# A change to a kernel

A Trainium2 kernel in raw Bass. Each change is traced through the code before it is run; then its result is given, and at the end why.

## The inputs

From the reference program:

~~~python
kernel_name = 'mk_xattn_seq_d1_seqx_r2_80a393'
~~~

The reference program's inputs, by name, type and shape:

~~~text
x: float32 [16, 512, 512]
ctx_1024: float32 [16, 512, 512]
L0_xattn_Wq: float32 [512, 512]
L0_xattn_bq: float32 [512]
L0_xattn_Wk: float32 [512, 512]
L0_xattn_bk: float32 [512]
L0_xattn_Wv: float32 [512, 512]
L0_xattn_bv: float32 [512]
L0_xattn_Wo: float32 [512, 512]
L0_xattn_bo: float32 [512]
L0_xattn_ln1_g: float32 [512]
L0_xattn_ln1_b: float32 [512]
L0_xattn_W1: float32 [512, 2048]
L0_xattn_b1: float32 [2048]
L0_xattn_W2: float32 [2048, 512]
L0_xattn_b2: float32 [512]
L0_xattn_ln2_g: float32 [512]
L0_xattn_ln2_b: float32 [512]
~~~

## The kernel

This version passes the check below. Parts that the changes do not touch are left out, as marked.

~~~python
import numpy as np
import concourse.bass as bass
from concourse import mybir
from contextlib import ExitStack
F32 = mybir.dt.float32
F32R = mybir.dt.float32r
BF16 = mybir.dt.bfloat16
U32 = mybir.dt.uint32
F16 = mybir.dt.float16
ALU = mybir.AluOpType
ACT = mybir.ActivationFunctionType
AX_X = mybir.AxisListType.X
P = 128
HEADS = 16
MASKED = -1e30
LN_EPS = 1e-5
PROB_BITS = 10
NORM_BOUND = 24.0
HALF_TOP = 16384.0
SUM_TOP = 8192.0
BACK = 2
class Item:
    def __init__(self, n):
        self.n, self.parity = n, n % 2
def due(window, slot, slots, items, first, span=1):
    for back in range(BACK + 1):
        k = slot + slots * back - first
        if 0 <= k < span and 0 <= window - back < items:
            yield Item(window - back), k
def after_first(steps):
    return [(item, k) for item, k in steps if item.n]
def wait_for(eng, sem, per, item, c):
    if per * item.n + c > 0:
        eng.wait_ge(sem, per * item.n + c)
def side_by_side(first, second, start, pace):
    at = 0
    for _ in first:
        at += 1
        if at > start and (at - start) % pace == 0:
            next(second)
    for _ in second:
        pass
class Bounds:
    def __init__(self, nc, stack, w1, w2, b1, g1, be1):
        def sb(name, shape, dt=F32):
            return stack.enter_context(nc.sbuf_tensor(name, shape, dt))
        def sem(name):
            return stack.enter_context(nc.semaphore(name))
        self.w1, self.w2 = (w.rearrange("r (c n) -> (r c) n", n=512) for w in (w1, w2))
        self.pairs = w2.shape[0] // (2 * P)
        self.mixed_w2 = nc.dram_tensor("mixed_w2", [P, self.pairs, 7, 256], F32, kind="Internal").ap()
# ... lines 52 to 58 left out
        self.part = sb("scan_part", [P, 1])
        self.top = sb("scan_top", [P, 4])
        self.value = sb("scale_value", [P, 4])
        self.power = sb("scale_power", [P, 4])
        self.scale = sb("scale", [P, 4])
        self.evac = sb("scale_evac", [P, 4])
        self.less = sb("scale_less", [P, 1])
        self.rows = nc.dram_tensor("scan_rows", [P, 4], F32, kind="Internal").ap()
# ... lines 67 to 69 left out
        self.mixed = sem("w2_mixed")
        self.mix_stored = sem("w2_mix_stored")
# ... lines 72 to 75 left out
        self.ready = sem("scales_ready")
    def tiles(self, step):
        w, k = (self.w2, step) if step < self.pairs else (self.w1, step - self.pairs)
        return [w[(2 * k + n) * P:(2 * k + n + 1) * P, :] for n in (1, 0)]
    def column(self, step):
        return 1 if step < self.pairs else 0
def attention(nc, stack, xT, cT, weights, biases, ctx_rows, stored, load_first, load_vectors, bounds):
    B, D, S = xT.shape
    KT = D // P
    GROUPS = HEADS // 4
    HD = D // HEADS
    QT = S // P
    VW = 3 * HD + 2
    SLOTS = 12 * GROUPS
    SCALE = float(HD) ** -0.5
    PROB_BIAS = PROB_BITS * float(np.log(2.0))
    assert D == S == 512 and HD == 32 and B % 2 == 0 and B > BACK
    CTX_LOAD = 14
    CTX_SPLIT = 24
    X_LOAD = 28
    X_SPLIT = 37
    LIN = 32
    OUT = LIN + 4
    MAX_AT = LIN + 25
    ROW_AT = MAX_AT + 11
    ST_AT = ROW_AT + 6
    PV_AT = ST_AT + 3
    UNITS = [("v", 0), ("v", 1), ("k", 0), ("q", 0), ("v", 2), ("k", 1), ("q", 1), ("v", 3),
             ("k", 2), ("q", 2), ("k", 3), ("q", 3)]
    KQ_INDEX = {u: n for n, u in enumerate(u for u in UNITS if u[0] != "v")}
    GROUP_READY = {t: OUT + 4 * UNITS.index(("q", t)) + 1 for t in range(GROUPS)}
    FIRST_LOADS = LIN + 4 * UNITS.index(("v", QT - 1)) + 5 - SLOTS
    VECTOR_LOADS = GROUP_READY[GROUPS - 1] - SLOTS + 1
    SCAN_LOAD = 42
    SCAN_LOOK = SLOTS + 2
    MIX = SLOTS - 2
    MIX_STORE = SLOTS + 11
    SCANS = 2
    MAX_UNITS = [(0, (0, 1, 2, 3)), (1, (0, 1)), (1, (2, 3)), (2, (0,)), (2, (1,)), (2, (2,)), (2, (3,)),
                 (3, (0,)), (3, (1,)), (3, (2,)), (3, (3,))]
    NMAX = len(MAX_UNITS)
    ST_UNITS = [((0, 0),), ((1, 0), (3, 3 * P)), ((2, 0),)]
    ST_WIDTH = [4 * P, 4 * P, 2 * P]
    FIRST = ("v", "c", "k", "q")
    FIRST_SPLITS = {at: [(w, j) for j in range(KT)] for w, at in (("k", LIN + 1), ("q", LIN + 5))}
    FIRST_TURN = [("v", j // 2) if j % 2 == 0 else ("c", j // 2) for j in range(2 * KT)]
    SHARED_MOVES = 2
    NCHUNK = 2 * KT
    CONSTS = 5 + 6 + 3 + 2
    RAW = KT
    PROBS = 4
    def sem(name):
        return stack.enter_context(nc.semaphore(name))
    with ExitStack() as held:
        def sb(name, shape, dt):
            return held.enter_context(nc.sbuf_tensor(name, shape, dt))
        with ExitStack() as place:
            place.enter_context(nc.sbuf_tensor("first_at", [P, 4, KT, S], F32))
            first = place.enter_context(nc.sbuf_tensor("first", [P, len(FIRST), KT, S], F32))
# ... lines 135 to 139 left out
        W = {w: sb(f"w{w}", [P, 2, KT, D], F32R) for w in "vkq"}
        raw = sb("raw", [P, RAW, D], F32)
        V = sb("V", [P, 2, QT, HEADS, VW], BF16)
# ... lines 143 to 148 left out
        onorm = sb("onorm", [P, 2, QT, 4, HD], F32)
        bias = {"k": sb("bk", [P, GROUPS], F32), "q": sb("bq", [P, GROUPS], F32)}
# ... lines 151 to 155 left out
        lin_ps = held.enter_context(nc.psum_tensor("lin_ps", [P, 2, 512], F32))
        max_ps = held.enter_context(nc.psum_tensor("max_ps", [P, 2, 512], F32))
        st_ps = held.enter_context(nc.psum_tensor("st_ps", [P, 2, 512], F32))
        o_ps = held.enter_context(nc.psum_tensor("o_ps", [P, 2, 512], F32))
# ... lines 160 to 184 left out
    o_out = sem("o_out")
    def chunk_of(kind, j):
        return {"c": 3 * KT, "x": 4 * KT}[kind] + j
    firsts = {"v": W["v"], "c": acts["c"], "k": W["k"], "q": W["q"]}
    def first_tile(kind):
        return FIRST.index(kind)
    def first_split(chunks, split_chunk):
        for kind, j in chunks:
            g = first_tile(kind)
            n = FIRST_TURN.index((kind, j)) if kind in "vc" else g * KT + j
            split_chunk(n, first_loaded[g * KT + j], first[:, g, j, :], firsts[kind][:, :, j, :])
    def heads_moves(t):
        for part in range(3):
            for i in range(4):
                four = stage[32 * i:32 * i + 32, t % 2, :, :, :].rearrange("p a b n -> p (a b) n")
                pick = (four[:, 0:3:2, :], four[:, 1:3, :], four[:, 0:4:3, :])[part]
                yield heads[32 * part:32 * part + 32, t, :, i, :].bitcast(F32), pick.bitcast(F32)
    def sync(sp):
        sources = {"v": weights["v"], "c": cT[0], "k": weights["k"], "q": weights["q"]}
        for kind, j in FIRST_TURN + [(k, j) for k in "kq" for j in range(KT)]:
# ... lines 205 to 215 left out
        for src, at in bounds.small_at:
            sp.dma_start(bounds.small[:, at], src).then_inc(bounds.small_loaded, 16)
        def source(a, item, j):
            return a[item.n, j * P:(j + 1) * P, :]
        for window in range(B + BACK):
            for s in range(SLOTS):
                for item, _ in due(window, s, SLOTS, B, SCAN_LOAD):
                    for n, src in enumerate(bounds.tiles(item.n)):
                        wait_for(sp, lo_done, NCHUNK, item, chunk_of("x", n) + 1)
                        sp.dma_start(raw[:, n, :], src).then_inc(raw_loaded[n], 16)
                for item, _ in due(window, s, SLOTS, B, MIX_STORE):
                    if item.n < bounds.pairs:
                        blocks = raw[:, :, :].rearrange("p i (h n) -> p (i h) n", n=256)
                        wait_for(sp, bounds.mixed, 5, item, 5)
                        for at, src in ((slice(0, 2), blocks[:, 0:4:3, :]), (slice(2, 4), blocks[:, 1:3, :]),
                                        (slice(4, 7), blocks[:, 4:7, :])):
                            sp.dma_start(bounds.mixed_w2[:, item.n, at, :], src).then_inc(bounds.mix_stored, 16)
                if (window, s) == (B, SCAN_LOOK - SLOTS + 2):
# ... lines 234 to 236 left out
                    sp.dma_start(raw[:, 0, :], bounds.rows.rearrange("p c -> (p c)").rearrange("(a n) -> a n", a=1)
                                 .to_broadcast([P, 4 * P])).then_inc(bounds.gathered, 16)
                for t in range(GROUPS):
                    for item, _ in due(window, s, SLOTS, B, GROUP_READY[t]):
                        wait_for(sp, lin_out, len(UNITS), item, UNITS.index(("q", t)) + 1)
                        wait_for(sp, st_done, SLOTS, item, 12 * t + 12 - SLOTS)
                        for n, (dst, src) in enumerate(heads_moves(t)):
                            if item.n == 0 and t < SHARED_MOVES and n % 2:
                                continue
                            sp.dma_start(dst, src).then_inc(heads_loaded[t], 16)
                if (window, s) == (B, FIRST_LOADS):
                    sp.wait_ge(lin_step, SLOTS * (B - 1) + 4 * UNITS.index(("v", QT - 1)) + 4)
                    for i in range(2):
                        sp.wait_ge(stored[i], 32 * GROUPS // 2)
                    load_first(sp)
                if (window, s) == (B, VECTOR_LOADS):
                    sp.wait_ge(lin_step, SLOTS * B)
                    load_vectors(sp)
                for j in range(KT):
                    for item, _ in after_first(due(window, s, SLOTS, B, CTX_LOAD + j)):
# ... lines 257 to 260 left out
                        if item.n <= bounds.pairs:
                            wait_for(sp, bounds.mix_stored, 48, item, 0)
                        sp.dma_start(raw[:, j, :], src).then_inc(raw_loaded[j], 16)
                    for item, _ in after_first(due(window, s, SLOTS, B, X_LOAD + 2 * j)):
                        src = source(xT, item, j)
                        wait_for(sp, lo_done, NCHUNK, item, chunk_of("c", j) + 1)
                        sp.dma_start(raw[:, j, :], src).then_inc(raw_loaded[j], 16)
                for t in range(GROUPS):
                    for item, _ in due(window, s, SLOTS, B, PV_AT + 12 * t + 14):
# ... lines 270 to 285 left out
    def gpsimd(pool):
# ... lines 287 to 309 left out
        for window in range(B + BACK):
            for s in range(SLOTS):
                for item, k in due(window, s, SLOTS, B, ST_AT, SLOTS):
# ... lines 313 to 315 left out
                    pool.tensor_tensor(prob_lo[:, k % 4, 0:w], probs[:, k % PROBS, 0:w],
                                       prob_hi[:, k % 4, 0:w], ALU.subtract).then_inc(pl_done, 1)
                for n, (out, in0, op, in1) in enumerate(((4, 0, ALU.add, 1), (5, 2, ALU.add, 3), (6, 1, ALU.add, 2),
                                                         (0, 0, ALU.subtract, 2), (3, 3, ALU.subtract, 1))):
                    for item, _ in due(window, s, SLOTS, B, MIX + 3 * n):
                        if item.n >= bounds.pairs:
                            continue
                        block = raw[:, :, :].rearrange("p i (h n) -> p (i h) n", n=256)
# ... lines 324 to 334 left out
    def scalar(act):
        def split(item, kind, j):
            wait_for(act, raw_loaded[j], 48 if j < SCANS else 32, item, 16 if kind == "x" else 0)
            act.activation(acts[kind][:, 0, j, :], raw[:, j, :], ACT.Copy).then_inc(hi_done, 1)
        def split_first(n, loaded, src, parts):
            act.wait_ge(loaded, 16)
            act.activation(parts[:, 0, :], src, ACT.Copy).then_inc(hi_done, 1)
        first_split(FIRST_TURN, split_first)
        for window in range(B + BACK):
            for s in range(SLOTS):
# ... lines 345 to 373 left out
                for j in range(KT):
                    for item, _ in after_first(due(window, s, SLOTS, B, CTX_SPLIT + 2 * j)):
                        wait_for(act, lin_step, SLOTS, item, 4 * UNITS.index(("k", 3)) + j + 1 - SLOTS)
                        split(item, "c", j)
                    for item, _ in due(window, s, SLOTS, B, X_SPLIT + 2 * j):
                        wait_for(act, lin_step, SLOTS, item, 4 * UNITS.index(("q", 3)) + j + 1 - SLOTS)
                        split(item, "x", j)
                for item, k in due(window, s, SLOTS, B, ST_AT, SLOTS):
# ... lines 382 to 391 left out
    def vector(dve):
        def split(item, kind, j):
            wait_for(dve, hi_done, NCHUNK, item, chunk_of(kind, j) + 1)
            dve.tensor_tensor(acts[kind][:, 1, j, :], raw[:, j, :], acts[kind][:, 0, j, :], ALU.subtract
                              ).then_inc(lo_done, 1)
        def split_first(n, loaded, src, parts):
            dve.wait_ge(hi_done, n + 1)
            dve.tensor_tensor(parts[:, 1, :], src, parts[:, 0, :], ALU.subtract).then_inc(lo_done, 1)
# ... lines 400 to 429 left out
        for window in range(B + BACK):
            for s in range(SLOTS):
# ... lines 432 to 438 left out
                for item, _ in due(window, s, SLOTS, B, SCAN_LOOK):
# ... lines 440 to 447 left out
                    top = bounds.top[:, bounds.column(item.n):bounds.column(item.n) + 1]
                    dve.tensor_tensor(top, top, bounds.part[:, :], ALU.max).then_inc(bounds.kept, 1)
                if (window, s) == (B, SCAN_LOOK - SLOTS + 10):
                    dve.wait_ge(bounds.gathered, 16)
# ... lines 452 to 580 left out
        def maximum_scores(window, s):
            for t in range(GROUPS):
                for item, k in due(window, s, SLOTS, B, MAX_AT + 12 * t, 12):
                    if k < NMAX:
                        scores_for_max(item, t, k)
# ... lines 586 to 618 left out
        def masks(window, s, opens):
            for item, k in due(window, s, SLOTS, B, ST_AT, SLOTS):
                unit = ST_UNITS[k % 3]
                tiles = st_ps[:, k % 2, :].rearrange("p (c n) -> p c n", n=P)[:, 0:KT:unit[-1][1] // P or KT, :]
                if opens:
                    wait_for(pe, exp_done, SLOTS, item, k + 1 - 2)
                last = pe.matmul(tiles, identb[:, :], mask_k[:, 0:len(unit), :] if k % 3 else mask_k0[:, :, :],
                                 start=opens, stop=not opens, skip_group_check=True)
                if not opens:
                    last.then_inc(st_done, 1)
        for window in range(B + BACK):
# ... lines 630 to 645 left out
    programs.row_stores = 32 * GROUPS // 2
# ... lines 647 to 649 left out
    programs.heads_read = [(st_done, SLOTS * (B - 1) + 12 * (t + 1)) for t in range(GROUPS)]
# ... lines 651 to 654 left out
    programs.o_read = (o_out, HEADS * B)
    return programs
class Programs:
    def __init__(self, sync, gpsimd, scalar, vector, tensor):
        self.sync, self.gpsimd, self.scalar, self.vector, self.tensor = sync, gpsimd, scalar, vector, tensor
FRONT_VECTORS = ("bo", "g1", "be1")
BACK_VECTORS = ("b2", "g2", "be2")
class Early:
    def __init__(self, nc, stack, d):
        self.FIRST, self.RAW, self.U = 4, 6, 2
        with ExitStack() as place:
            def sb(name, shape, dt=F32):
                return place.enter_context(nc.sbuf_tensor(name, shape, dt))
# ... lines 668 to 673 left out
        self.stored = [stack.enter_context(nc.semaphore(f"stored{i}")) for i in range(2)]
        self.raw_loaded = [stack.enter_context(nc.semaphore(f"w_loaded{i}")) for i in range(self.RAW)]
        self.o_loaded = [stack.enter_context(nc.semaphore(f"o_loaded{u}")) for u in range(self.U)]
        self.x_loaded = stack.enter_context(nc.semaphore("x_loaded"))
        self.columns_loaded = stack.enter_context(nc.semaphore("columns_loaded"))
        self.front_loaded = stack.enter_context(nc.semaphore("front_loaded"))
        self.back_loaded = stack.enter_context(nc.semaphore("back_loaded"))
    def load_blocks(self, sp, u, rows, loaded):
        for b in range(P // 32):
            src = rows.rearrange("(a t) (j b f) -> b t j a f", t=32, f=32, b=P // 32)[b]
            dst = self.o_in[32 * b:32 * b + 32, u, :].rearrange("t (j a f) -> t j a f", f=32, a=P // 32)
            sp.dma_start(dst, src).then_inc(loaded[u], 16)
    def load_tokens(self, sp, ctx_rows, x):
        for u in range(self.U):
            self.load_blocks(sp, u, ctx_rows[u * P:(u + 1) * P, :], self.o_loaded)
        sp.dma_start(self.x_in[:, :, :], x.rearrange("(u p) n -> p u n", p=P)).then_inc(self.x_loaded, 16)
    def load_first(self, sp, ctx_rows, x, wo, columns):
        T = self.U * P
        for n in range(self.FIRST):
            sp.dma_start(self.raw[:, n, :], wo[n * P:(n + 1) * P, :]).then_inc(self.raw_loaded[n], 16)
        self.load_tokens(sp, ctx_rows[0:T, :], x[0:T, :])
        for tile, src in columns:
            sp.dma_start(tile[:, :], src).then_inc(self.columns_loaded, 16)
    def load_vectors(self, sp, vectors):
        for names, loaded in ((FRONT_VECTORS, self.front_loaded), (BACK_VECTORS, self.back_loaded)):
            for v in names:
                src = vectors[v].rearrange("(a n) -> a n", a=1)
                sp.dma_start(self.vec[v][:, :], src.to_broadcast([P, src.shape[1]])).then_inc(loaded, 16)
def feed(nc, stack, ctx_rows, x, wo, w1, w2, b1c, bvc, early, out, bounds, before):
    N, D = x.shape
    FF = w1.shape[1]
    KT, FT = D // P, FF // P
    U = early.U
    T = U * P
    CHUNKS = N // T
    SLOTS = FT
    assert early.FIRST == KT
    assert D == 512 and FT == 16 and N % T == 0 and CHUNKS % 2 == 0 and CHUNKS > BACK
    LOAD = 0
    ADD_BO = 2
    OTR = 2
    PROJ = 5
    RES = 6
# ... lines 717 to 723 left out
    STORE = RES2 + 9
    W1Q = FF // 512
    RAW = early.RAW
    PAIRS = FT // 2
    PRODUCTS = 7
    HALVES = ((0, 1, 2, 3), (4, 5, 6))
    HS = 4
    HF = 3
    def sem(name):
        return stack.enter_context(nc.semaphore(name))
    raw, o_in, x_in, vec = early.raw, early.o_in, early.x_in, early.vec
    raw_loaded, o_loaded, x_loaded = early.raw_loaded, early.o_loaded, early.x_loaded
    front_loaded, back_loaded = early.front_loaded, early.back_loaded
    x1_rows = nc.dram_tensor("x1_rows", [T, D], F32, kind="Internal").ap()
    with ExitStack() as held:
        def sb(name, shape, dt=F32):
            return held.enter_context(nc.sbuf_tensor(name, shape, dt))
        def skip(name, nbytes):
            sb(name, [P, nbytes], mybir.dt.uint8)
# ... lines 743 to 754 left out
        hs = sb("hs", [P, HS, 2, PRODUCTS, P], F16)
        skip("over_V", 25088 - 12288 + 2048 - 14336)
        hf = sb("hf", [P, HF, PRODUCTS + 2, P])
        W2 = sb("W2", [P, PAIRS, 2, PRODUCTS, 256], F16)
        skip("over_rest", 65536 + 9216 - 13824 - 57344)
        b1s = sb("b1s", [P, FT])
        stats = sb("stats", [P, 2, U, 6])
# ... lines 762 to 766 left out
        front = held.enter_context(nc.psum_tensor("front", [P, 2, 512], F32))
        h_ps = held.enter_context(nc.psum_tensor("h_ps", [P, 2, 512], F32))
        acc = held.enter_context(nc.psum_tensor("acc", [P, 4, 512], F32))
    w_hi = sem("w_hi")
    w_lo = sem("w_lo")
    b1_scaled = sem("b1_scaled")
# ... lines 773 to 793 left out
    h_out = sem("h_out")
# ... lines 795 to 800 left out
    wo_chunks = [(wo.rearrange("(k p) n -> k p n", p=P)[j], Wo[:, :, j, :]) for j in range(KT)]
    w1_at = [(w1[j * P:(j + 1) * P, q * 512:(q + 1) * 512], W1[:, :, j, q * 512:(q + 1) * 512])
             for q in range(W1Q) for j in range(KT)]
    mixed = bounds.mixed_w2.rearrange("p a m n -> p (a m n)")
    blocks = W2[:, :, :, :, :].rearrange("p a h m n -> p (a h m) n")
    w2_at = []
    for c in range(PAIRS * PRODUCTS // 2):
        at, end = (2 * PRODUCTS * (g // PRODUCTS) + g % PRODUCTS for g in (2 * c, 2 * c + 1))
        parts = [blocks[:, n + at:n + end + 1:end - at, :] for n in (0, PRODUCTS)]
        w2_at.append((mixed[:, c * 512:(c + 1) * 512], parts))
    order = [("w1", n) for n in range(8)] + [("w2", n) for n in range(4)] + [("w1", n) for n in range(8, 12)]
    order += [("w2", n) for n in range(4, 11)] + [("w1", n) for n in range(12, 16)]
    order += [("w2", n) for n in range(11, len(w2_at))]
    chunks = wo_chunks + [{"w1": w1_at, "w2": w2_at}[w][n] for w, n in order]
    def w1_chunks(f):
        return KT + order.index(("w1", 4 * (f // (FT // W1Q)) + KT - 1)) + 1
    def w2_chunks(p):
        return KT + order.index(("w2", (PRODUCTS * (p + 1) - 1) // 2)) + 1
    def heads_group(n):
        last = 2 * n + 1
        end = 13824 + 7168 * (last // PRODUCTS) + 512 * (PRODUCTS + last % PRODUCTS + 1)
        return min((end - 1) // 16384, 4)
    def split_slot(n):
        return n if n < KT else PROJ + (n - KT) * 2 // 3
    def raw_slot(n):
        k = n % RAW
        return raw[:, k, :] if k < early.FIRST else more_raw[:, k - early.FIRST, :]
    def part_of(n, part):
        if n >= KT and order[n - KT][0] == "w2":
            return chunks[n][1][part]
        return chunks[n][1][:, part, :]
    def raw_of(n):
        if n >= KT and order[n - KT][0] == "w2":
            return raw_slot(n).rearrange("p (h n) -> p h n", h=2)
        return raw_slot(n)
    def weights_due(window, slot, behind=0):
        if window <= BACK:
            return [n for n in range(len(chunks)) if split_slot(n) + behind == slot + SLOTS * window]
        return []
    LNS = 2 * U + 4
    scale_w1, scale_w2, scale_x1, scale_h = (bounds.scale[:, n:n + 1] for n in range(4))
    h_evac, y_evac, y_less = bounds.evac[:, 0:1], bounds.evac[:, 3:4], bounds.less[:, 0:1]
    weight_scale = [None] * KT + [{"w1": scale_w1, "w2": scale_w2}[w] for w, _ in order]
    acc_products = acc[:, :, :].rearrange("p b (h n) -> p (b h) n", h=2)
    BV_AT = PROJ - 1
    bv_parts = turned[:, 1, :, :, 0:P]
    def sync(sp):
        def token_rows(a, item):
            return a[item.n * T:(item.n + 1) * T, :]
        for window in range(CHUNKS + BACK):
            for s in range(SLOTS):
# ... lines 852 to 868 left out
                if (window, s) == (0, 0):
                    sp.wait_ge(*before.inputs_read)
                    for n in range(early.FIRST, RAW):
                        sp.dma_start(raw_slot(n), chunks[n][0]).then_inc(raw_loaded[n], 16)
                for n in weights_due(window, s, 1):
                    if n + RAW < len(chunks):
                        sp.wait_ge(w_lo, n + 1)
                        sp.dma_start(raw_slot(n), chunks[n + RAW][0]).then_inc(raw_loaded[n % RAW], 16)
                for item, _ in due(window, s, SLOTS, CHUNKS, STORE):
                    dst = token_rows(out, item).rearrange("(u p) n -> p u n", p=P)
# ... lines 879 to 883 left out
        for window in range(CHUNKS + BACK):
# ... lines 885 to 912 left out
    def scalar(act):
        def root(norm, item):
            wait_for(act, ln_var[norm], 1, item, 1)
            act.activation(sd[:, norm, :], ve[:, norm, :], ACT.Sqrt).then_inc(ln_sd[norm], 1)
        for window in range(CHUNKS + BACK):
            for s in range(SLOTS):
# ... lines 919 to 942 left out
                for n in weights_due(window, s):
                    act.wait_ge(raw_loaded[n % RAW], 16 * (n // RAW + 1))
                    if n == 0:
                        act.wait_ge(*before.inputs_read)
                    if n == KT:
                        act.wait_ge(bounds.ready, 2)
                    if n >= KT and order[n - KT][0] == "w2":
                        act.wait_ge(*(before.heads_read + [before.o_read])[heads_group(order[n - KT][1])])
                    if n < KT:
                        act.activation(part_of(n, 0), raw_slot(n), ACT.Copy).then_inc(w_hi, 1)
                    else:
                        act.activation(part_of(n, 0), raw_of(n), ACT.Copy, scale=weight_scale[n]
                                       ).then_inc(w_hi, 1)
# ... lines 956 to 959 left out
                for item, k in due(window, s, SLOTS, CHUNKS, FFN1 + 3, FT):
                    if k % 2 == 0:
                        p = k // 2
                        if item.n == 0 and p == 0:
                            act.wait_ge(*before.probs_read)
                        wait_for(act, h_mixed, 3 * PAIRS, item, 3 * p + 3)
                        wait_for(act, ffn_done, FT, item, 2 * (p + 1 - HS))
                        act.activation(hs[:, p % HS, 0, :, :], hf[:, (PAIRS * item.n + p) % HF, 1:1 + PRODUCTS, :], ACT.Copy
                                       ).then_inc(h_hi, 1)
                for item, f in due(window, s, SLOTS, CHUNKS, FFN1, FT):
                    if item.n == 0 and f == 0:
                        act.wait_ge(b1_scaled, 1)
                        act.wait_ge(*before.heads_read[0])
                    p = f // 2
                    wait_for(act, h_done, FT, item, f + 1)
                    wait_for(act, h_lo, PAIRS, item, p + 1 - HF)
                    h = hf[:, (PAIRS * item.n + p) % HF, :, :]
                    to = h[:, 0:2, :] if f % 2 else h[:, 2:9:6, :]
                    act.activation(to, h_ps[:, f % 2, 0:T].rearrange("p (u n) -> p u n", u=U), ACT.Relu,
                                   bias=b1s[:, f:f + 1], scale=h_evac).then_inc(h_out, 1)
                yield
    def vector(dve):
        def statistics(norm, item, u, tile):
            dve.bn_stats(stats[:, norm, u, :], tile).then_inc(ln_step[norm], 1)
        def variance(norm, item, tiles):
            wait_for(dve, ln_step[norm], LNS, item, U)
            dve.tensor_copy(gate[:, norm, :], stats[:, norm, 0, 0:1]).then_inc(ln_step[norm], 1)
            for u in range(U):
                dve.bn_aggr(mv[:, norm, u, :], stats[:, norm, u, :]).then_inc(ln_step[norm], 1)
            wait_for(dve, ln_step[norm], LNS, item, 2 * U + 1)
            dve.tensor_scalar(ve[:, norm, :], mv[:, norm, :, 1], LN_EPS, None, ALU.add).then_inc(ln_var[norm], 1)
            for u, tile in enumerate(tiles):
                dve.scalar_tensor_tensor(out=tile, in0=tile, scalar=mv[:, norm, u, 0:1],
                                         in1=vec[f"g{norm + 1}"][:, :], op0=ALU.subtract, op1=ALU.mult
                                         ).then_inc(ln_scaled[norm], 1)
# ... lines 995 to 1012 left out
        for window in range(CHUNKS + BACK):
            for s in range(SLOTS):
                if (window, s) == (0, OTR):
                    dve.wait_ge(*before.v_read)
                if (window, s) == (0, BV_AT + 1):
                    dve.wait_ge(front_loaded, 16 * len(FRONT_VECTORS))
                    dve.wait_ge(early.columns_loaded, 32)
                    dve.wait_ge(bounds.ready, 2)
                    dve.tensor_scalar(b1s[:, :], b1c[:, :], scale_h, None, ALU.mult).then_inc(b1_scaled, 1)
                    dve.wait_ge(bv_done, 1)
# ... lines 1023 to 1054 left out
                for n in weights_due(window, s):
                    dve.wait_ge(w_hi, n + 1)
                    if n < KT:
                        dve.tensor_tensor(part_of(n, 1), raw_slot(n), part_of(n, 0), ALU.subtract
                                          ).then_inc(w_lo, 1)
                    else:
                        dve.scalar_tensor_tensor(out=part_of(n, 1), in0=raw_of(n), scalar=weight_scale[n],
                                                 in1=part_of(n, 0), op0=ALU.mult, op1=ALU.subtract
                                                 ).then_inc(w_lo, 1)
                for u in range(U):
                    for item, _ in due(window, s, SLOTS, CHUNKS, RES + u):
# ... lines 1066 to 1115 left out
    def tensor(pe):
        for window in range(CHUNKS + BACK):
            for s in range(SLOTS):
# ... lines 1119 to 1155 left out
                for item, k in due(window, s, SLOTS, CHUNKS, FFN2, FT):
                    p, half = k // 2, k % 2
                    if p == 0:
                        wait_for(pe, y_part, 6, item, (4, 6)[half] - 6)
                        if item.n == 0:
                            pe.wait_ge(*(before.st_read, before.o_read)[half])
                    if item.n == 0 and half == 0:
                        pe.wait_ge(w_lo, w2_chunks(p))
                    if half == 0:
                        wait_for(pe, h_lo, PAIRS, item, p + 1)
                    for n in HALVES[half]:
                        for m, (aa, aw) in enumerate(((0, 0), (0, 1), (1, 0))):
                            last = pe.matmul(acc_products[:, n, :], hs[:, p % HS, aa, n, :], W2[:, p, aw, n, :],
                                             start=(p == 0 and m == 0 and n % 2 == 0),
                                             stop=(p == PAIRS - 1 and m == 2), skip_group_check=True)
                    last.then_inc(ffn_done, 1)
                yield
    return Programs(sync, gpsimd, scalar, vector, tensor)
INPUTS = ["xT", "cT", "x", "Wq", "Wk", "Wv", "Wo", "W1", "W2", "bq", "bk", "bv", "b1",
          "bo", "g1", "be1", "b2", "g2", "be2"]
FEED_AFTER = 38
FEED_PACE = 2
def build(nc, a, out):
    tokens, d = a["x"].shape
    ctx_rows = nc.dram_tensor("ctx_rows", [tokens, d], F32, kind="Internal").ap()
    vectors = {v: a[v] for v in FRONT_VECTORS + BACK_VECTORS}
    with ExitStack() as stack:
        bounds = Bounds(nc, stack, a["W1"], a["W2"], a["b1"], a["g1"], a["be1"])
        b1c = stack.enter_context(nc.sbuf_tensor("b1c", list(a["b1"].shape), F32))
        bvc = stack.enter_context(nc.sbuf_tensor("bvc", list(a["bv"].shape), F32))
        early = Early(nc, stack, d)
# ... lines 1187 to 1190 left out
        two = feed(nc, stack, ctx_rows, a["x"], a["Wo"], a["W1"], a["W2"], b1c, bvc, early, out, bounds, one)
        block = stack.enter_context(nc.Block())
        @block.sync
        def _(sp):
            side_by_side(one.sync(sp), two.sync(sp), one.full_slots + FEED_AFTER, FEED_PACE)
        @block.gpsimd
        def _(pool):
            side_by_side(one.gpsimd(pool), two.gpsimd(pool), one.full_slots + FEED_AFTER, FEED_PACE)
        @block.scalar
        def _(act):
            side_by_side(one.scalar(act), two.scalar(act), one.full_slots + FEED_AFTER, FEED_PACE)
        @block.vector
        def _(dve):
            side_by_side(one.vector(dve), two.vector(dve), one.full_slots + FEED_AFTER, FEED_PACE)
        @block.tensor
        def _(pe):
            side_by_side(one.tensor(pe), two.tensor(pe), one.full_slots + FEED_AFTER, FEED_PACE)
def kernel(**inputs):
    import concourse.bacc as bacc
    from concourse.bass_utils import run_bass_kernel_spmd
    def given(name):
        return np.asarray(inputs[name])
    def columns(v):
        return v.reshape(-1, P).T
# ... lines 1215 to 1224 left out
    for name in INPUTS:
        arrays["in_" + name] = np.ascontiguousarray(layout[name])
        args[name] = nc.dram_tensor("in_" + name, arrays["in_" + name].shape, F32, kind="ExternalInput").ap()
    out = nc.dram_tensor("out", [b * s, d], F32, kind="ExternalOutput").ap()
# ... lines 1229 to 1232 left out
~~~

## The check

Each version is built for the chip and then run in the instruction-level simulator with its race detector on. The run must end, and the outputs must be finite and agree with the reference within bounds. A version can fail by a data race, a semaphore race, a deadlock, NaN or inf, wrong values, a read of memory that it has not written, or a refusal by the build. The simulator fills memory that was never written with NaN and refuses most reads of bytes that still belong to an earlier tile.

## Change 1, to the kernel above

~~~diff
--- before.py
+++ after.py
@@ -48,7 +48,7 @@
             return stack.enter_context(nc.semaphore(name))
         self.w1, self.w2 = (w.rearrange("r (c n) -> (r c) n", n=512) for w in (w1, w2))
         self.pairs = w2.shape[0] // (2 * P)
-        self.mixed_w2 = nc.dram_tensor("mixed_w2", [P, self.pairs, 7, 256], F32, kind="Internal").ap()
+        self.w2_halves = nc.dram_tensor("w2_halves", [P, self.pairs, 2, 7, 256], F16, kind="Internal").ap()
         b1_cols, norm_cols = b1.shape[1], g1.shape[0] // P
         self.small_at = [(b1, slice(0, b1_cols))]
         for n, v in enumerate((g1, be1)):
@@ -63,12 +63,18 @@
         self.scale = sb("scale", [P, 4])
         self.evac = sb("scale_evac", [P, 4])
         self.less = sb("scale_less", [P, 1])
+        self.row_value = sb("row_value", [P, 2])
+        self.row_power = sb("row_power", [P, self.pairs])
+        self.mix_hi = sb("mix_hi", [P, 3, 256], F16)
         self.rows = nc.dram_tensor("scan_rows", [P, 4], F32, kind="Internal").ap()
         self.cleared = sem("scan_cleared")
         self.small_loaded = sem("scan_small_loaded")
         self.seen = sem("scan_seen")
         self.mixed = sem("w2_mixed")
-        self.mix_stored = sem("w2_mix_stored")
+        self.row_step = sem("row_step")
+        self.half_hi = sem("w2_half_hi")
+        self.half_lo = sem("w2_half_lo")
+        self.halves_stored = sem("w2_halves_stored")
         self.kept = sem("scan_kept")
         self.spread = sem("scan_spread")
         self.gathered = sem("scan_gathered")
@@ -77,6 +83,11 @@
     def tiles(self, step):
         w, k = (self.w2, step) if step < self.pairs else (self.w1, step - self.pairs)
         return [w[(2 * k + n) * P:(2 * k + n + 1) * P, :] for n in (1, 0)]
+    def mixes(self, raw):
+        block = raw[:, :, :].rearrange("p i (h n) -> p (i h) n", n=256)
+        half = raw[:, :, :].bitcast(F16).rearrange("p i (h n) -> p (i h) n", n=512)
+        return block, ((block[:, 4:7, :], self.mix_hi[:, :, :], half[:, 4:7, 0:256]),
+                       (block[:, 0:4, :], half[:, 4:8, 256:512], half[:, 0:4, 0:256]))
     def column(self, step):
         return 1 if step < self.pairs else 0
 def attention(nc, stack, xT, cT, weights, biases, ctx_rows, stored, load_first, load_vectors, bounds):
@@ -90,7 +101,7 @@
     SCALE = float(HD) ** -0.5
     PROB_BIAS = PROB_BITS * float(np.log(2.0))
     assert D == S == 512 and HD == 32 and B % 2 == 0 and B > BACK
-    CTX_LOAD = 14
+    CTX_LOAD = 18
     CTX_SPLIT = 24
     X_LOAD = 28
     X_SPLIT = 37
@@ -109,7 +120,9 @@
     SCAN_LOAD = 42
     SCAN_LOOK = SLOTS + 2
     MIX = SLOTS - 2
-    MIX_STORE = SLOTS + 11
+    HALF_HI = (SLOTS + 6, SLOTS + 12)
+    HALF_LO = (SLOTS + 7, SLOTS + 13)
+    HALF_STORE = (SLOTS + 8, SLOTS + 14)
     SCANS = 2
     MAX_UNITS = [(0, (0, 1, 2, 3)), (1, (0, 1)), (1, (2, 3)), (2, (0,)), (2, (1,)), (2, (2,)), (2, (3,)),
                  (3, (0,)), (3, (1,)), (3, (2,)), (3, (3,))]
@@ -223,13 +236,6 @@
                     for n, src in enumerate(bounds.tiles(item.n)):
                         wait_for(sp, lo_done, NCHUNK, item, chunk_of("x", n) + 1)
                         sp.dma_start(raw[:, n, :], src).then_inc(raw_loaded[n], 16)
-                for item, _ in due(window, s, SLOTS, B, MIX_STORE):
-                    if item.n < bounds.pairs:
-                        blocks = raw[:, :, :].rearrange("p i (h n) -> p (i h) n", n=256)
-                        wait_for(sp, bounds.mixed, 5, item, 5)
-                        for at, src in ((slice(0, 2), blocks[:, 0:4:3, :]), (slice(2, 4), blocks[:, 1:3, :]),
-                                        (slice(4, 7), blocks[:, 4:7, :])):
-                            sp.dma_start(bounds.mixed_w2[:, item.n, at, :], src).then_inc(bounds.mix_stored, 16)
                 if (window, s) == (B, SCAN_LOOK - SLOTS + 2):
                     sp.wait_ge(bounds.kept, B)
                     sp.dma_start(bounds.rows, bounds.top[:, :]).then_inc(bounds.spread, 16)
@@ -244,6 +250,15 @@
                             if item.n == 0 and t < SHARED_MOVES and n % 2:
                                 continue
                             sp.dma_start(dst, src).then_inc(heads_loaded[t], 16)
+                for g, at in enumerate((slice(4, 7), slice(0, 4))):
+                    for item, _ in due(window, s, SLOTS, B, HALF_STORE[g]):
+                        if item.n >= bounds.pairs:
+                            continue
+                        _, parts = bounds.mixes(raw)
+                        for part, ready in ((0, bounds.half_hi), (1, bounds.half_lo)):
+                            wait_for(sp, ready, 2, item, g + 1)
+                            sp.dma_start(bounds.w2_halves[:, item.n, part, at, :], parts[g][1 + part]
+                                         ).then_inc(bounds.halves_stored, 16)
                 if (window, s) == (B, FIRST_LOADS):
                     sp.wait_ge(lin_step, SLOTS * (B - 1) + 4 * UNITS.index(("v", QT - 1)) + 4)
                     for i in range(2):
@@ -259,7 +274,7 @@
                         if j < SCANS:
                             wait_for(sp, bounds.seen, SCANS, item, 2)
                         if item.n <= bounds.pairs:
-                            wait_for(sp, bounds.mix_stored, 48, item, 0)
+                            wait_for(sp, bounds.halves_stored, 64, item, 0)
                         sp.dma_start(raw[:, j, :], src).then_inc(raw_loaded[j], 16)
                     for item, _ in after_first(due(window, s, SLOTS, B, X_LOAD + 2 * j)):
                         src = source(xT, item, j)
@@ -320,7 +335,7 @@
                     for item, _ in due(window, s, SLOTS, B, MIX + 3 * n):
                         if item.n >= bounds.pairs:
                             continue
-                        block = raw[:, :, :].rearrange("p i (h n) -> p (i h) n", n=256)
+                        block, _ = bounds.mixes(raw)
                         if n == 0:
                             for i in range(SCANS):
                                 wait_for(pool, raw_loaded[i], 48, item, 32)
@@ -378,6 +393,19 @@
                     for item, _ in due(window, s, SLOTS, B, X_SPLIT + 2 * j):
                         wait_for(act, lin_step, SLOTS, item, 4 * UNITS.index(("q", 3)) + j + 1 - SLOTS)
                         split(item, "x", j)
+                for g in range(2):
+                    for item, _ in due(window, s, SLOTS, B, HALF_HI[g]):
+                        if item.n >= bounds.pairs:
+                            continue
+                        _, parts = bounds.mixes(raw)
+                        src, hi, _ = parts[g]
+                        if g == 0:
+                            wait_for(act, bounds.row_step, 4, item, 4)
+                            wait_for(act, bounds.halves_stored, 64, item, 0)
+                        else:
+                            wait_for(act, bounds.half_lo, 2, item, 1)
+                        wait_for(act, bounds.mixed, 5, item, (3, 5)[g])
+                        act.activation(hi, src, ACT.Copy, scale=bounds.row_value[:, 1:2]).then_inc(bounds.half_hi, 1)
                 for item, k in due(window, s, SLOTS, B, ST_AT, SLOTS):
                     w = ST_WIDTH[k % 3]
                     wait_for(act, st_done, SLOTS, item, k + 1)
@@ -447,6 +475,29 @@
                         dve.wait_ge(bounds.cleared, 1)
                     top = bounds.top[:, bounds.column(item.n):bounds.column(item.n) + 1]
                     dve.tensor_tensor(top, top, bounds.part[:, :], ALU.max).then_inc(bounds.kept, 1)
+                    if item.n < bounds.pairs:
+                        value, scale = bounds.row_value[:, 0:1], bounds.row_value[:, 1:2]
+                        power = bounds.row_power[:, item.n:item.n + 1]
+                        dve.tensor_scalar(value, bounds.part[:, :], 1e-12, None, ALU.max).then_inc(bounds.row_step, 1)
+                        dve.wait_ge(bounds.row_step, 4 * item.n + 1)
+                        dve.tensor_scalar(power.bitcast(U32), value.bitcast(U32), 0x7F800000, None, ALU.bitwise_and
+                                          ).then_inc(bounds.row_step, 1)
+                        dve.wait_ge(bounds.row_step, 4 * item.n + 2)
+                        dve.reciprocal(value, power).then_inc(bounds.row_step, 1)
+                        dve.wait_ge(bounds.row_step, 4 * item.n + 3)
+                        wait_for(dve, bounds.half_hi, 2, item, 0)
+                        dve.tensor_scalar(scale, value, SUM_TOP, None, ALU.mult).then_inc(bounds.row_step, 1)
+                for g in range(2):
+                    for item, _ in due(window, s, SLOTS, B, HALF_LO[g]):
+                        if item.n >= bounds.pairs:
+                            continue
+                        _, parts = bounds.mixes(raw)
+                        src, hi, lo = parts[g]
+                        wait_for(dve, bounds.half_hi, 2, item, g + 1)
+                        wait_for(dve, bounds.row_step, 4, item, 4)
+                        wait_for(dve, bounds.mixed, 5, item, (3, 5)[g])
+                        dve.scalar_tensor_tensor(out=lo, in0=src, scalar=bounds.row_value[:, 1:2], in1=hi,
+                                                 op0=ALU.mult, op1=ALU.subtract).then_inc(bounds.half_lo, 1)
                 if (window, s) == (B, SCAN_LOOK - SLOTS + 10):
                     dve.wait_ge(bounds.gathered, 16)
                     dve.tensor_reduce(bounds.top[:, :], raw[:, 0, :].rearrange("p (r c) -> p c r", c=4), AX_X, ALU.max
@@ -727,8 +778,10 @@
     PAIRS = FT // 2
     PRODUCTS = 7
     HALVES = ((0, 1, 2, 3), (4, 5, 6))
+    BLOCK = (0, 3, 1, 2, 4, 5, 6)
     HS = 4
     HF = 3
+    W2_LOAD_AT = (7, 7, 13, 19, 22)
     def sem(name):
         return stack.enter_context(nc.semaphore(name))
     raw, o_in, x_in, vec = early.raw, early.o_in, early.x_in, early.vec
@@ -758,6 +811,7 @@
         W2 = sb("W2", [P, PAIRS, 2, PRODUCTS, 256], F16)
         skip("over_rest", 65536 + 9216 - 13824 - 57344)
         b1s = sb("b1s", [P, FT])
+        h_evac = sb("h_evac", [P, PAIRS])
         stats = sb("stats", [P, 2, U, 6])
         mv = sb("mv", [P, 2, U, 2])
         gate = sb("gate", [P, 2, 1])
@@ -769,7 +823,8 @@
         acc = held.enter_context(nc.psum_tensor("acc", [P, 4, 512], F32))
     w_hi = sem("w_hi")
     w_lo = sem("w_lo")
-    b1_scaled = sem("b1_scaled")
+    w2_loaded = [sem(f"w2_loaded{p}") for p in range(PAIRS)]
+    h_scales = sem("h_scales")
     bv_hi = sem("bv_hi")
     bv_lo = sem("bv_lo")
     bv_done = sem("bv_done")
@@ -801,46 +856,27 @@
     wo_chunks = [(wo.rearrange("(k p) n -> k p n", p=P)[j], Wo[:, :, j, :]) for j in range(KT)]
     w1_at = [(w1[j * P:(j + 1) * P, q * 512:(q + 1) * 512], W1[:, :, j, q * 512:(q + 1) * 512])
              for q in range(W1Q) for j in range(KT)]
-    mixed = bounds.mixed_w2.rearrange("p a m n -> p (a m n)")
-    blocks = W2[:, :, :, :, :].rearrange("p a h m n -> p (a h m) n")
-    w2_at = []
-    for c in range(PAIRS * PRODUCTS // 2):
-        at, end = (2 * PRODUCTS * (g // PRODUCTS) + g % PRODUCTS for g in (2 * c, 2 * c + 1))
-        parts = [blocks[:, n + at:n + end + 1:end - at, :] for n in (0, PRODUCTS)]
-        w2_at.append((mixed[:, c * 512:(c + 1) * 512], parts))
-    order = [("w1", n) for n in range(8)] + [("w2", n) for n in range(4)] + [("w1", n) for n in range(8, 12)]
-    order += [("w2", n) for n in range(4, 11)] + [("w1", n) for n in range(12, 16)]
-    order += [("w2", n) for n in range(11, len(w2_at))]
-    chunks = wo_chunks + [{"w1": w1_at, "w2": w2_at}[w][n] for w, n in order]
+    chunks = wo_chunks + w1_at
     def w1_chunks(f):
-        return KT + order.index(("w1", 4 * (f // (FT // W1Q)) + KT - 1)) + 1
-    def w2_chunks(p):
-        return KT + order.index(("w2", (PRODUCTS * (p + 1) - 1) // 2)) + 1
-    def heads_group(n):
-        last = 2 * n + 1
-        end = 13824 + 7168 * (last // PRODUCTS) + 512 * (PRODUCTS + last % PRODUCTS + 1)
+        return KT + 4 * (f // (FT // W1Q)) + KT
+    def heads_group(p):
+        end = 13824 + 2 * PRODUCTS * 512 * (p + 1)
         return min((end - 1) // 16384, 4)
+    W2_LOAD = [W2_LOAD_AT[heads_group(p)] for p in range(PAIRS)]
     def split_slot(n):
-        return n if n < KT else PROJ + (n - KT) * 2 // 3
+        return n if n < KT else PROJ + n - KT
     def raw_slot(n):
         k = n % RAW
         return raw[:, k, :] if k < early.FIRST else more_raw[:, k - early.FIRST, :]
     def part_of(n, part):
-        if n >= KT and order[n - KT][0] == "w2":
-            return chunks[n][1][part]
         return chunks[n][1][:, part, :]
-    def raw_of(n):
-        if n >= KT and order[n - KT][0] == "w2":
-            return raw_slot(n).rearrange("p (h n) -> p h n", h=2)
-        return raw_slot(n)
     def weights_due(window, slot, behind=0):
         if window <= BACK:
             return [n for n in range(len(chunks)) if split_slot(n) + behind == slot + SLOTS * window]
         return []
     LNS = 2 * U + 4
     scale_w1, scale_w2, scale_x1, scale_h = (bounds.scale[:, n:n + 1] for n in range(4))
-    h_evac, y_evac, y_less = bounds.evac[:, 0:1], bounds.evac[:, 3:4], bounds.less[:, 0:1]
-    weight_scale = [None] * KT + [{"w1": scale_w1, "w2": scale_w2}[w] for w, _ in order]
+    y_evac, y_less = bounds.evac[:, 3:4], bounds.less[:, 0:1]
     acc_products = acc[:, :, :].rearrange("p b (h n) -> p (b h) n", h=2)
     BV_AT = PROJ - 1
     bv_parts = turned[:, 1, :, :, 0:P]
@@ -870,6 +906,14 @@
                     sp.wait_ge(*before.inputs_read)
                     for n in range(early.FIRST, RAW):
                         sp.dma_start(raw_slot(n), chunks[n][0]).then_inc(raw_loaded[n], 16)
+                for p in range(PAIRS):
+                    if (window, s) == (W2_LOAD[p] // SLOTS, W2_LOAD[p] % SLOTS):
+                        sp.wait_ge(*(before.heads_read + [before.o_read])[heads_group(p)])
+                        sp.wait_ge(bounds.halves_stored, 64 * PAIRS)
+                        if heads_group(p) == 4:
+                            for i in range(2):
+                                sp.wait_ge(early.stored[i], before.row_stores * (CHUNKS // 2))
+                        sp.dma_start(W2[:, p, :, :, :], bounds.w2_halves[:, p, :, :, :]).then_inc(w2_loaded[p], 16)
                 for n in weights_due(window, s, 1):
                     if n + RAW < len(chunks):
                         sp.wait_ge(w_lo, n + 1)
@@ -946,13 +990,10 @@
                         act.wait_ge(*before.inputs_read)
                     if n == KT:
                         act.wait_ge(bounds.ready, 2)
-                    if n >= KT and order[n - KT][0] == "w2":
-                        act.wait_ge(*(before.heads_read + [before.o_read])[heads_group(order[n - KT][1])])
                     if n < KT:
                         act.activation(part_of(n, 0), raw_slot(n), ACT.Copy).then_inc(w_hi, 1)
                     else:
-                        act.activation(part_of(n, 0), raw_of(n), ACT.Copy, scale=weight_scale[n]
-                                       ).then_inc(w_hi, 1)
+                        act.activation(part_of(n, 0), raw_slot(n), ACT.Copy, scale=scale_w1).then_inc(w_hi, 1)
                 for item, _ in due(window, s, SLOTS, CHUNKS, NORM1):
                     root(0, item)
                 for item, _ in due(window, s, SLOTS, CHUNKS, NORM2):
@@ -968,7 +1009,7 @@
                                        ).then_inc(h_hi, 1)
                 for item, f in due(window, s, SLOTS, CHUNKS, FFN1, FT):
                     if item.n == 0 and f == 0:
-                        act.wait_ge(b1_scaled, 1)
+                        act.wait_ge(h_scales, 4)
                         act.wait_ge(*before.heads_read[0])
                     p = f // 2
                     wait_for(act, h_done, FT, item, f + 1)
@@ -976,7 +1017,7 @@
                     h = hf[:, (PAIRS * item.n + p) % HF, :, :]
                     to = h[:, 0:2, :] if f % 2 else h[:, 2:9:6, :]
                     act.activation(to, h_ps[:, f % 2, 0:T].rearrange("p (u n) -> p u n", u=U), ACT.Relu,
-                                   bias=b1s[:, f:f + 1], scale=h_evac).then_inc(h_out, 1)
+                                   bias=b1s[:, f:f + 1], scale=h_evac[:, p:p + 1]).then_inc(h_out, 1)
                 yield
     def vector(dve):
         def statistics(norm, item, u, tile):
@@ -1018,7 +1059,17 @@
                     dve.wait_ge(front_loaded, 16 * len(FRONT_VECTORS))
                     dve.wait_ge(early.columns_loaded, 32)
                     dve.wait_ge(bounds.ready, 2)
-                    dve.tensor_scalar(b1s[:, :], b1c[:, :], scale_h, None, ALU.mult).then_inc(b1_scaled, 1)
+                    power = bounds.row_power
+                    dve.tensor_scalar(power[:, :], power[:, :], scale_w2, 1.0 / SUM_TOP, ALU.mult, ALU.mult
+                                      ).then_inc(h_scales, 1)
+                    dve.wait_ge(h_scales, 1)
+                    dve.tensor_scalar(h_evac[:, :], power[:, :], bounds.evac[:, 0:1], None, ALU.mult
+                                      ).then_inc(h_scales, 1)
+                    dve.tensor_scalar(b1s[:, :], b1c[:, :], scale_h, None, ALU.mult).then_inc(h_scales, 1)
+                    dve.wait_ge(h_scales, 3)
+                    b1_pairs = b1s[:, :].rearrange("p (k n) -> p k n", n=2)
+                    dve.tensor_tensor(b1_pairs, b1_pairs, power[:, :].unsqueeze(2).to_broadcast([P, PAIRS, 2]),
+                                      ALU.mult).then_inc(h_scales, 1)
                     dve.wait_ge(bv_done, 1)
                     dve.tensor_tensor(bo_row0[:, :], front[:, 1, :], vec["bo"][:, :], ALU.add).then_inc(bo_step, 1)
                     dve.wait_ge(bo_step, 1)
@@ -1058,7 +1109,7 @@
                         dve.tensor_tensor(part_of(n, 1), raw_slot(n), part_of(n, 0), ALU.subtract
                                           ).then_inc(w_lo, 1)
                     else:
-                        dve.scalar_tensor_tensor(out=part_of(n, 1), in0=raw_of(n), scalar=weight_scale[n],
+                        dve.scalar_tensor_tensor(out=part_of(n, 1), in0=raw_slot(n), scalar=scale_w1,
                                                  in1=part_of(n, 0), op0=ALU.mult, op1=ALU.subtract
                                                  ).then_inc(w_lo, 1)
                 for u in range(U):
@@ -1160,12 +1211,12 @@
                         if item.n == 0:
                             pe.wait_ge(*(before.st_read, before.o_read)[half])
                     if item.n == 0 and half == 0:
-                        pe.wait_ge(w_lo, w2_chunks(p))
+                        pe.wait_ge(w2_loaded[p], 16)
                     if half == 0:
                         wait_for(pe, h_lo, PAIRS, item, p + 1)
                     for n in HALVES[half]:
                         for m, (aa, aw) in enumerate(((0, 0), (0, 1), (1, 0))):
-                            last = pe.matmul(acc_products[:, n, :], hs[:, p % HS, aa, n, :], W2[:, p, aw, n, :],
+                            last = pe.matmul(acc_products[:, n, :], hs[:, p % HS, aa, n, :], W2[:, p, aw, BLOCK[n], :],
                                              start=(p == 0 and m == 0 and n % 2 == 0),
                                              stop=(p == PAIRS - 1 and m == 2), skip_group_check=True)
                     last.then_inc(ffn_done, 1)
~~~

### Trace

**1. The hunks in order.**
- `Bounds`: `mixed_w2` becomes `w2_halves` [P, 8, 2, 7, 256] F16. New are `row_value`, `row_power`, `mix_hi` (8 + 32 + 1536 bytes) and the semaphores `row_step`, `half_hi`, `half_lo`, `halves_stored`. `mixes` gives the raw views.
- Constants: `CTX_LOAD` 14 to 18; `HALF_HI`, `HALF_LO`, `HALF_STORE` replace `MIX_STORE`.
- Attention sync: three fp32 stores become four F16 stores per item, and the context load waits for 64 per item.
- gpsimd takes its view from `mixes`; scalar adds hi copies; vector adds row scales and lo parts.
- Feed: `BLOCK`, `W2_LOAD_AT`, `h_evac`, `w2_loaded[8]`, `h_scales`. W2 leaves the weight chunks and is loaded by DMA. Bias, evacuation scale and matmul index change.

**2. Views.** `raw` is [P, 4, 512] F32, so the F16 view is [P, 4, 1024], split to [P, 8, 512]. Each block of 256 fp32 is 1024 bytes: F16 0:256 is its lower 512 bytes, 256:512 its upper 512. Group 0 reads blocks 4..6, puts hi in `mix_hi`, and lo in the lower halves of 4..6. Group 1 reads blocks 0..3, puts hi in the upper halves of 4..7, and lo in the lower halves of 0..3. Shapes are [3,256] and [4,256] on both sides.

**3. Does the in-place lo destroy unread input?** Element i reads bytes 4i..4i+3 and writes 2i..2i+1, which belong to element i//2, already read. The Trainium skill warns of overlap when a 2-port mode splits a single-source operation. This one has two SBUF tensor inputs, and in0 is fp32, so neither that split nor 2x_1P applies. Both inputs start at partition 0.

**4. Does hi of group 1 land on bytes in use?** Upper halves of 4..6 are the source of lo group 0, and act waits `half_lo` 2n+1. The stores of group 0 read `mix_hi` and the lower halves, which are disjoint bytes. Block 7 is the upper part of `raw[:, 3, :]`, last used by the x split. Act waits `mixed` 5n+5; the pool's `lo_done` waits before writing block 6 in the same slot are left out (lines 324 to 334).

**5. Mix counts.** Pool sums run at slots 46, 49, 52, 55, 58 and give blocks 4, 5, 6, 0, 3. Hi group 0 at slot 54 waits `mixed` 5n+3, so 4..6 are complete. Group 1 at 60 waits 5n+5. For item 0 these are 3 and 5, item 4 has 23 and 25, item 7 has 38 and 40. Lo waits `half_hi` 2n+1 and 2n+2, so the source is overwritten only after act has read it.

**6. Reuse of buffers.** `mix_hi` of item n is written after `halves_stored` 64n. All four stores of n-1 have then completed, and those of n cannot yet have been issued, since they need `half_hi` 2n+1. No early completion from the next item can fill the count. The raw reload for item n, slot 18 of window n, waits 64n for every j while n <= 8. Item n-1 stores at slots 8 and 14 of that window, so the wait is issued after them. Item 7 ends at 512 and item 8's load waits for 512. Item 0 skips its context load.

**7. Row scales.** Vector writes `value`, waits 4n+1, writes `power`, waits 4n+2, takes the reciprocal, waits 4n+3, then writes `scale`. Each same-engine read after write has its wait, which the skill requires on this engine. The overwrite of `scale` waits `half_hi` 2n, act's two earlier reads; the lo reads precede it on the same engine, and vector's wait 4n+3, on an instruction that it issued after them, covers them. The producer of `part` is partly left out, but the existing max already reads it just before.

**8. Is the scaling consistent?** W2 is multiplied by 8192/power. Hidden values get power · `scale_w2` / 8192 through both `h_evac[:, p]` and `b1s`. The product is again `scale_w2` times the h scale, so `y_evac` fits. The factor is positive, so Relu commutes with it. `b1s` column f = 2k+n receives power column k. A scaled weight stays under 16384 and a sum of two under 32768, inside fp16 range.

**9. `h_scales`.** Increments go power, `h_evac`, `b1s`, corrected `b1s`. The waits 1 and 3 cover the operands read, and act waits 4. That `bounds.ready` 2 covers `evac` column 0 lies in left-out `scales` code.

**10. Product order.** Formerly positions 0..6 held blocks 0, 3, 1, 2, 4, 5, 6. Blocks are now stored in natural order and `BLOCK = (0, 3, 1, 2, 4, 5, 6)` picks the same ones.

**11. W2 over the heads.** Ends are 13824 + 7168(p+1): 20992, 28160, 35328, 42496, 49664, 56832, 64000, 71168. Groups are 1, 1, 2, 2, 3, 3, 3, 4. Each waits for the highest group touched, and `st_done` is monotone. Pair 7 passes 65536 and waits `o_read` and both `stored`. `hf` ends at 13824, so `heads_read[0]` covers it.

**12. Can SP block on its own later work?** Taking `full_slots` as 768 (its line is left out), feed step k runs after attention slot 768+38+2(k+1)-1. Step 22 follows slot 851. The last row block is at 720 + 77 + 36 + 14 = 847, already issued. The target is 64 · 16 = 1024 per semaphore, matching `32 * GROUPS // 2` per item. Steps 7, 13, 19 follow slots 821, 833, 845, while the last score units of those groups are at 817, 829, 841. No cycle appears.

**13. Attention-side cycles.** In window n+1 the order is row scale at 2, pool at 4, act at 6, vector at 7, SP at 8, then pool 10, act 12, vector 13, SP 14. Every wait between engines in these steps points to an earlier slot.

**14. Remaining feed waits.** Chunks are now 20: 4 Wo and 16 W1 at slots 5..20. `w1_chunks` gives 8, 12, 16, 20, the position of each quarter's last chunk plus one. W1's act wait remains `inputs_read`. PE reads pair p after `w2_loaded[p]` 16, a dedicated semaphore, and SP issues that load after `halves_stored` 512, so the DRAM read is ordered. The half-1 matmuls follow half 0 on PE.

**15. Space.** The new tiles hold 1576 bytes in `Bounds` and 32 in feed. The total and the tiles after `over_rest` cannot be formed from the printed lines.

**16. Weighing.** No printed line yields a fault. The riskiest access is hi of group 1 written into raw beside pending work, closed by `wait_for(act, bounds.half_lo, 2, item, 1)` and the `mixed` wait. Residual risk is in the unseen space total, the tiles shifted by `h_evac`, and the unseen `evac` ordering. The forecast is a pass.

Verdict before the run: it passes the check (chance of passing: 79 in 100).

### Result

The version passed the check.

## Why change 1 passed

A near version failed with a data race:

~~~text
RaceCondition: Single-core race (core 0)
WRITE(W2) without proper synchronization with prior op READ(onorm) that updates stored1 to 1008, but this WRITE only waited on stored1 >= 992. Both are SDMA packets (numbered per (queue, engine) ring, over the whole run, in the order their producers registered them): prior is packets on HWDGE queue of SP (qSPDynamicHW) engines 0 (#1413 on engine 0); current is packets on HWDGE queue of SP (qSPDynamicHW) engines 0,1,2,3,4,5,6,7,8,9,10,11,12,13,14,15 (#1415 on engine 0): the two DMAs spray these bytes over their engines differently (or the simulator does not know which engine moves which byte of [cut]
[cut]
~~~

From that version to this one:

~~~diff
--- before.py
+++ after.py
@@ -911,4 +911,7 @@
                         sp.wait_ge(*(before.heads_read + [before.o_read])[heads_group(p)])
                         sp.wait_ge(bounds.halves_stored, 64 * PAIRS)
+                        if heads_group(p) == 4:
+                            for i in range(2):
+                                sp.wait_ge(early.stored[i], before.row_stores * (CHUNKS // 2))
                         sp.dma_start(W2[:, p, :, :, :], bounds.w2_halves[:, p, :, :, :]).then_inc(w2_loaded[p], 16)
                 for n in weights_due(window, s, 1):
~~~

Pair 7 of `W2` is the tight spot. By `end = 13824 + 2 * PRODUCTS * 512 * (p + 1)` it covers bytes 64000 to 71168 of the reused region, crosses 65536, and so falls in group 4. There `before.o_read` counts `o_out`; it does not count the DMAs that read the attention rows out of `onorm`. Those are counted by `stored`, with `32 * GROUPS // 2` = 64 per item on each semaphore.

The near version had only the `o_read` and `halves_stored` waits before this load. Its message names WRITE(W2) against READ(onorm): the read raises `stored1` to 1008, while the write had waited for 992 only. Both ran on SP's queue, but that puts a later write after an earlier read only within one engine's ring. The message says that the two DMAs spray these bytes over their engines differently, or that the simulator does not know which engine moves which byte, and the Trainium skill's DMA page says that nothing orders DMAs across the engines; the completion semaphore does.

The added `sp.wait_ge(early.stored[i], before.row_stores * (CHUNKS // 2))` asks for every increment on both semaphores. With 16 items, which fits the message, that is 1024, above 1008. Pair 7 is likely the write meant: the message does not number the pair, but the added wait applies only to group 4.

On a chip. No chip run of this version is shown, and a pass in the simulator leaves that open.

The trace in hindsight. The forecast was right. Steps 11 and 12 decided it: pair 7 waits both `stored` semaphores, and the row stores are issued by slot 847, before feed step 22 after slot 851. Neither named `onorm`, or said why `o_read` is too weak; step 16 ranked the hi copy into `raw` as riskiest instead.

Step 11 is true but leaves a gap. Its "st_done is monotone" covers the lower groups for pairs 0 to 6 only, since pair 7, as the step says next, waits `o_read`, which counts `o_out`. The bytes 64000 to 65536 of pair 7 are heads group 3, covered because SP had already waited `heads_read[3]` for pairs 4 to 6.

Steps 4, 7, 9, 12 and 15 leaned on left-out lines or an assumed 768. The pass settles, for this run, the space total, the `evac` order and the wait cycles.

To carry over. When a DMA load takes over the bytes of a buffer that earlier DMAs read out, check that it waits for the full completion count of those outgoing DMAs; a semaphore for the compute step before them does not order them, and the same issuing queue does so only where the read and the later write of the same bytes share one engine's ring.
